# A change to a kernel

A Trainium2 kernel in raw Bass. Each change is traced through the code before it is run; then its result is given, and at the end why.

## The inputs

From the reference program:

~~~python
kernel_name = 'mk_adaln_d1_jaxref_r4_e579e9'
~~~

The reference program's inputs, by name, type and shape:

~~~text
L0_attn_x: float32 [4, 2048, 256]
L0_attn_w_in: float32 [768, 256]
L0_attn_kernel_offsets: float32 [16, 16]
L0_attn_kernel_amplitudes: float32 [16, 16]
L0_attn_kernel_sharpness: float32 [16, 16]
L0_ffn_w_gate: float32 [704, 256]
L0_ffn_w_up: float32 [704, 256]
L0_ffn_w_down: float32 [256, 704]
L0_c: float32 [4, 256]
L0_wmod: float32 [256, 1536]
~~~

## The kernel

This version passes the check below. Parts that the changes do not touch are left out, as marked.

~~~python
import concourse.bass as bass
from concourse import mybir
from contextlib import ExitStack
P = 128
HD = 16
BLOCK = 16
VW = 32
CH = 512
PARTS = 3
Q_PARTS = (0, 0, 1, 1, 0, 2)
K_PARTS = (0, 1, 0, 1, 2, 0)
STACK = len(Q_PARTS) * HD
SHIFT_ROWS = 2
LO_SCALE = 2.0 ** 11
def adaln_block_kernel(nc, x_in, w_in, offs, amps, sharp, w_gate, w_up, w_down, c_in, wmod, out):
    fp32, bf16, fp16, i32 = mybir.dt.float32, mybir.dt.bfloat16, mybir.dt.float16, mybir.dt.int32
    ALU, ACT, AX = mybir.AluOpType, mybir.ActivationFunctionType, mybir.AxisListType
    B, L, D = x_in.shape
    H, KG = offs.shape
    FF = w_gate.shape[0]
    NT = L // P
    NC = L // CH
    TPC = CH // P
# ... lines 24 to 27 left out
    GW = G2 // P
# ... lines 29 to 41 left out
    with ctx:
        def sem(name):
            return ctx.enter_context(nc.semaphore(name))
        def held(stack):
            return lambda name, shape, dt: stack.enter_context(nc.sbuf_tensor(name, shape, dt))
        def psum(stack):
            return lambda name, shape, dt: stack.enter_context(nc.psum_tensor(name, shape, dt))
        START = 2
        ready = lambda i: i + START + 1
        free2 = lambda i: i + START - 1
        free1 = lambda i: i + START
        def chain(eng, done, base):
            count = [0]
            def link(ins):
                count[0] += 1
                ins.then_inc(done, 1)
                eng.wait_ge(done, base + count[0])
                return count[0]
            return link
# ... lines 61 to 66 stand in the diff
        ln_tmp = keep("ln_tmp", [P, 5, T], fp32)
        rstd = keep("rstd", [P, T], fp32)
        nmr = keep("nmr", [P, T], fp32)
        wguT = keep("wguT", [P, FC, 2 * FF], fp32)
        wdT = keep("wdT", [P, FT, D], fp32)
        def ln_statistics(dve, link, s_var, s_sqrt, turn):
# ... lines 73 to 79 left out
            nc.vector.scalar_tensor_tensor(out=var, in0=sq, scalar=0.25, in1=m2,
                                           op0=ALU.mult, op1=ALU.add).then_inc(s_var, 1)
# ... lines 82 to 98 left out
        with ExitStack() as st:
# ... lines 100 to 109 left out
            s_xin = sem("s_xin")
            s_win = sem("s_win")
            s_small = sem("s_small")
            s_consts = sem("s_consts")
            s_pool1 = sem("s_pool1")
            s_dve1 = sem("s_dve1")
            s_silu = sem("s_silu")
            s_rep = sem("s_rep")
            s_modp = sem("s_modp")
            s_modr = sem("s_modr")
            s_grel = sem("s_grel")
            s_gexp = sem("s_gexp")
            s_gout = sem("s_gout")
            s_var = sem("s_var")
# ... lines 124 to 130 stand in the diff
            s_fte = sem("s_fte")
            s_fload = sem("s_fload")
            s_fq = sem("s_fq")
            with ExitStack() as st1:
                sb1, ps1 = held(st1), psum(st1)
                NG = H * KG
                rel_i = sb1("rel_i", [P, GW], i32)
                rel = sb1("rel", [P, GW], fp32)
                par = sb1("par", [P, 3, NG], fp32)
                bump = sb1("bump", [P, NG, GW], fp32)
                bump2 = sb1("bump2", [P, NG, GW], fp32)
# ... lines 142 to 147 stand in the diff
                    @block.sync
                    def _(sp):
                        with sp.Fori(0, B) as b:
                            for q in range(NC):
                                sp.dma_start(X[:, bass.ds(b * NT + q * TPC, TPC), :],
                                             x_in[bass.ds(b, 1), q * CH:(q + 1) * CH, :].rearrange(
                                                 "a (t p) d -> p (a t) d", p=P)).then_inc(s_xin, 16)
                    @block.scalar
                    def _(act):
                        act.dma_start(par[:, 0, :], offs.rearrange("h k -> (h k)").partition_broadcast(P)).then_inc(s_small, 16)
                        act.dma_start(par[:, 1, :], sharp.rearrange("h k -> (h k)").partition_broadcast(P)).then_inc(s_small, 16)
                        act.dma_start(par[:, 2, :], amps.rearrange("h k -> (h k)").partition_broadcast(P)).then_inc(s_small, 16)
                        with nc.allow_non_contiguous_dma(reason="1024 values of c"):
                            for f in range(FC):
                                act.dma_start(c_raw[:, f, :], c_in[:, f * P:(f + 1) * P].rearrange(
                                    "b p -> p b")).then_inc(s_small, 16)
                        act.dma_start(w_raw[:], w_in.rearrange("(t p) d -> p t d", p=P)).then_inc(s_win, 16)
                        act.dma_start(wmod_sb[:], wmod.rearrange("(f p) n -> p f n", p=P)).then_inc(s_win, 16)
                        act.wait_ge(s_small, (3 + FC) * 16)
                        nc.scalar.activation(c_act[:], c_raw[:], ACT.Silu).then_inc(s_silu, 1)
                        for t in range(3 * D // P):
                            act.wait_ge(s_wt, t + 1)
                            nc.scalar.copy(winT[:, :, t * P:(t + 1) * P], pt[t % 2][:, :, 0:P]).then_inc(s_wte, 1)
                        act.wait_ge(s_grel, 1)
                        nc.scalar.activation(bump2[:], bump[:], ACT.Exp).then_inc(s_gexp, 1)
                        act.wait_ge(s_var, 1)
                        nc.scalar.activation(ln_tmp[:, 1, :], ln_tmp[:, 4, :], ACT.Sqrt).then_inc(s_sqrt, 1)
                    @block.gpsimd
                    def _(pool):
                        nc.gpsimd.memset(ident[:], 0.0)
                        nc.gpsimd.memset(revid[:], 0.0)
                        nc.gpsimd.iota(rel_i[:], pattern=[[1, GW]], base=-(L - 1), channel_multiplier=GW).then_inc(s_pool1, 1)
                        pool.wait_ge(s_pool1, 1)
                        nc.gpsimd.affine_select(out=ident[:], in_=ident[:], compare_op=ALU.not_equal, fill=1.0,
                                                base=0, pattern=[[-1, P]], channel_multiplier=1)
                        nc.gpsimd.affine_select(out=revid[:], in_=revid[:], compare_op=ALU.not_equal, fill=1.0,
                                                base=-(P - 1), pattern=[[1, P]], channel_multiplier=1).then_inc(s_consts, 1)
                    @block.vector
                    def _(dve):
                        link = chain(dve, s_dve1, 0)
                        dve.wait_ge(s_silu, 1)
                        nc.vector.tensor_copy(c_rep[:], c_act[:].unsqueeze(3).broadcast_to((P, FC, B, P))).then_inc(s_rep, 1)
# ... lines 190 to 194 left out
                        wide = lambda k: par[:, k, :].unsqueeze(2).broadcast_to((P, NG, GW))
                        link(nc.vector.tensor_tensor(bump[:], wide(0), rel[:].unsqueeze(1).broadcast_to((P, NG, GW)), ALU.subtract))
                        link(nc.vector.tensor_tensor(bump2[:], bump[:], wide(1), ALU.mult))
                        nc.vector.tensor_tensor(bump[:], bump2[:], bump[:], ALU.mult).then_inc(s_grel, 1)
                        dve.wait_ge(s_gexp, 1)
                        link(nc.vector.tensor_tensor(bump[:], bump2[:], wide(2), ALU.mult))
# ... lines 201 to 207 stand in the diff
                                dve.wait_ge(s_modp, k + 1)
                                src, dst = pm[k % 2][:, 0, 0:D], mod_row[:, slot, b, :]
                                if fix == "as is":
                                    nc.vector.tensor_copy(dst, src).then_inc(s_modr, 1)
                                elif fix == "one more":
                                    nc.vector.tensor_scalar_add(dst, src, 1.0).then_inc(s_modr, 1)
                                else:
# ... lines 215 to 221 left out
                                    nc.vector.tensor_tensor(dst, sgn[:, 0:D], dst, ALU.mult).then_inc(s_modr, 1)
                                k += 1
                        for piece in range(2):
                            for f in range(FC):
                                dve.wait_ge(s_modp, k + 1)
                                src, dst = pm[k % 2][:, 0, 0:B], mod_col[:, piece, f, :]
                                nc.vector.tensor_scalar_add(dst, src, float(piece)).then_inc(s_modr, 1)
                                k += 1
                        dve.wait_ge(s_xin, 16 * B * NC)
# ... lines 231 to 235 left out
                        dve.wait_ge(s_modr, 4 * B + 2 * FC + T // 2)
                        ln_statistics(dve, link, s_var, s_sqrt, 1)
                    @block.tensor
                    def _(pe):
# ... lines 240 to 259 left out
                        for piece in range(2):
                            for fo in range(FC):
                                pe.wait_ge(s_modr, k - 1)
                                for f in range(FC):
                                    last = nc.tensor.matmul(pm[k % 2][:, 0, 0:B],
                                                            wmod_sb[:, f, piece * D + fo * P:piece * D + (fo + 1) * P],
                                                            c_act[:, f, :], start=(f == 0), stop=(f == FC - 1))
# ... lines 267 to 278 stand in the diff
                DN = 2 * FT * D
                f_raw = sb1("f_raw", [P, FR], fp32)
                f_q = sb1("f_q", [P, FR], fp32)
                f_xn = sb1("f_xn", [P, FR], fp32)
                f_tmp = sb1("f_tmp", [P, FR], fp32)
                f_max = sb1("f_max", [P, FR // BLOCK], fp32)
# ... lines 285 to 296 left out
                with nc.Block() as block:
                    @block.sync
                    def _(sp):
                        sp.wait_ge(s_fz, 1)
                        for which, w in enumerate((w_gate, w_up)):
                            at = which * FT * D
                            full = FT - 1 if FTAIL < P else FT
                            sp.dma_start(f_raw[:, at:at + full * D].rearrange("p (t d) -> p t d", d=D),
                                         w[0:full * P, :].rearrange("(t p) d -> p t d", p=P)).then_inc(s_fload, 16)
                            if FTAIL < P:
                                sp.dma_start(f_raw[0:FTAIL, at + full * D:at + FT * D], w[full * P:FF, :]).then_inc(s_fload, 16)
                        sp.dma_start(f_raw[:, DN:].rearrange("p (t d) -> p t d", d=FF),
                                     w_down.rearrange("(t p) d -> p t d", p=P)).then_inc(s_fload, 16)
                    @block.vector
                    def _(dve):
                        link = chain(dve, s_fdve, 0)
                        nc.vector.memset(f_raw[:], 0.0).then_inc(s_fz, 1)
                        dve.wait_ge(s_fload, 16 * (5 if FTAIL < P else 3))
                        quantise(link, f_raw[:], f_q[:], f_max[:], f_inv[:], f_xn[:], f_tmp[:])
                        dve.sem_inc(s_fq, 1)
                    @block.tensor
                    def _(pe):
                        pe.wait_ge(s_fq, 1)
                        for k, job in enumerate(jobs):
                            if k >= 2:
                                pe.wait_ge(s_fte, k - 1)
                            for f, (src, rows, cols, dst) in enumerate(job):
                                last = nc.tensor.transpose(pf[k % 2][0:cols, f, 0:rows], src, ident[0:rows, 0:rows])
                            last.then_inc(s_ft, 1)
                    @block.scalar
                    def _(act):
                        for k, job in enumerate(jobs):
                            act.wait_ge(s_ft, k + 1)
                            for f, (src, rows, cols, dst) in enumerate(job):
                                last = nc.scalar.copy(dst, pf[k % 2][0:cols, f, 0:rows])
                            last.then_inc(s_fte, 1)
            with ExitStack() as st1:
                sb1, ps1 = held(st1), psum(st1)
# ... lines 335 to 343 left out
                s_hn, s_tp, s_hT, s_v, s_vsb = (sem(n) for n in ("s_hn", "s_tp", "s_hT", "s_v", "s_vsb"))
                s_qk, s_hi, s_rest, s_mid, s_lo = (sem(n) for n in ("s_qk", "s_hi", "s_rest", "s_mid", "s_lo"))
                s_part = [sem(f"s_part{i}") for i in range(2)]
                s_vst = [sem(f"s_vst{i}") for i in range(2)]
                with nc.Block() as block:
                    @block.vector
                    def _(dve):
                        dve.sem_inc(s_rest, START)
                        with dve.Fori(0, B) as b:
                            for q in range(NC):
                                g, u = b * NC + q, q % 2
                                dve.wait_ge(s_tp, free2(g))
# ... lines 356 to 361 left out
                                for m in range(NU):
                                    i = g * NU + m
                                    dve.wait_ge(s_hi, i + 1)
                                    nc.vector.scalar_tensor_tensor(
                                        out=rest[:, m % 2, :], in0=pqk[m % 2][:, :], scalar=(HD ** -0.5 if m < FC else 1.0),
                                        in1=part[:, m % 2, 0, :], op0=ALU.mult, op1=ALU.subtract).then_inc(s_rest, 1)
# ... lines 368 to 371 left out
                    def _(pe):
                        pe.sem_inc(s_tp, START)
                        pe.sem_inc(s_v, START)
                        with pe.Fori(0, B) as b:
                            for q in range(NC):
                                g, u = b * NC + q, q % 2
                                pe.wait_ge(s_hn, g + 1)
                                pe.wait_ge(s_hT, free1(g))
# ... lines 380 to 386 left out
                                pe.wait_ge(s_hT, ready(g))
                                for m in range(NU):
                                    is_k = m >= FC
                                    col = (0 if is_k else 2 * D) + (m % FC) * P
                                    pe.wait_ge(s_rest, free2(g * NU + m))
# ... lines 392 to 395 left out
                                pe.wait_ge(s_vsb, free1(g))
# ... lines 397 to 402 left out
                    def _(act):
# ... lines 404 to 408 left out
                        with act.Fori(0, B) as b:
                            for q in range(NC):
                                g, u = b * NC + q, q % 2
                                act.wait_ge(s_tp, ready(g))
                                act.wait_ge(s_v, free2(g))
# ... lines 414 to 419 left out
                                for m in range(NU):
# ... lines 421 to 423 left out
                                    nc.scalar.mul(part[:, m % 2, 0, :], pqk[m % 2][:, :],
                                                  HD ** -0.5 if m < FC else 1.0).then_inc(s_hi, 1)
                                    act.wait_ge(s_rest, ready(i))
                                    nc.scalar.copy(part[:, m % 2, 1, :], rest[:, m % 2, :]).then_inc(s_mid, 1)
                                act.wait_ge(s_v, ready(g))
# ... lines 429 to 431 left out
                    def _(sp):
                        with sp.Fori(0, B) as b:
                            for q in range(NC):
                                g, u = b * NC + q, q % 2
                                rq = NC - 1 - q
                                for m in range(NU):
                                    scr, at = (q_scr, q) if m < FC else (k_scr, rq)
                                    sp.wait_ge(s_lo, g * NU + m + 1)
                                    f = m % FC
                                    sp.dma_start(scr[bass.ds(b, 1), :, f * P:(f + 1) * P, at * CH:(at + 1) * CH].rearrange(
                                        "a s p c -> p (a s) c"), part[:, m % 2, :, :]).then_inc(s_part[m % 2], 16)
                                sp.wait_ge(s_vsb, ready(g))
                                sp.dma_start(v_scr[bass.ds(b, 1), rq * TPC:(rq + 1) * TPC, :, :].rearrange(
                                    "a t p d -> p (a t) d"), vsb[:, u, :, :]).then_inc(s_vst[u], 16)
                        for i in range(2):
                            sp.wait_ge(s_part[i], 16 * (B * NC * (NU // 2) + 1))
                            sp.wait_ge(s_vst[i], 16 * (B * NC // 2 + 1))
        LEAD = 2
        QUAD = 4
# ... lines 451 to 456 stand in the diff
            max_tab = sb("max_tab", [P, TW], fp16)
            q_st = sb("q_st", [P, 2, L], bf16)
            k_st = sb("k_st", [P, 2, L], bf16)
            v_st = sb("v_st", [P, 2, NT, VW], fp32)
            probs = sb("probs", [P, 2 * QUAD, CH], fp32)
            accT = sb("accT", [P, 2, CH], fp32)
            half_out = sb("half_out", [P, 2, HW], bf16)
            half_max = sb("half_max", [P, 2, TPC, 2], fp32)
# ... lines 465 to 501 stand in the diff
                    pool.wait_ge(s_setup, 1)
                    nc.gpsimd.memset(v_st[:, :, :, HD:HD + 1], 1.0).then_inc(s_setup, 1)
                    pool.wait_ge(s_setup, 2)
                    nc.gpsimd.memset(k_st[STACK:STACK + SHIFT_ROWS, :, :], 1.0)
            with nc.Block() as block:
                @block.sync
                def _(sp):
                    def load_tables(h):
                        for part_no in range(2):
                            sp.dma_start(bias_tab[:, h % 2, part_no, :] if isinstance(h, int) else
                                         bias_tab[:, bass.ds(h % 2, 1), part_no, :].rearrange("p a y -> p (a y)"),
                                         bass.AP(g_scr, (part_no * H + h) * G2, [[1, P], [1, TW]])).then_inc(s_tab, 16)
                    def load_item(h, b, u):
                        for scr, rows, order in ((q_scr, q_st, Q_PARTS), (k_scr, k_st, K_PARTS)):
                            for blk, pt_no in enumerate(order):
                                sp.dma_start(rows[blk * HD:(blk + 1) * HD, u, :],
                                             scr[b, pt_no, bass.ds(h * HD, HD), :]).then_inc(s_stack[u], 16)
                        sp.dma_start(v_st[:, u, :, 0:HD], v_scr[b, :, :, bass.ds(h * HD, HD)].rearrange(
                            "t p d -> p t d")).then_inc(s_stack[u], 16)
                    def store_shift(i, pr, u, c):
                        sp.wait_ge(s_shT, ready(i))
                        for r in range(SHIFT_ROWS):
                            sp.dma_start(q_st[STACK + r:STACK + r + 1, u, c * CH:(c + 1) * CH].rearrange(
                                "a (t p) -> a t p", p=P), shiftT[r * TPC:(r + 1) * TPC, pr, :]).then_inc(s_shrow[pr], 16)
                    def head(h, last):
                        for b in range(B):
# ... lines 528 to 532 left out
                            if not (last and b + 2 >= B):
                                sp.wait_ge(s_log, ready((h * B + b + 1) * NC * NT - 1))
                                sp.wait_ge(s_pv, ready((h * B + b + 1) * NC * NQ - 1))
# ... lines 536 to 539 left out
                    for pr in range(2):
                        sp.sem_inc(s_shrow[pr], 16 * SHIFT_ROWS)
# ... lines 542 to 549 left out
                def _(pe):
                    def max_tile(i, u, c, k):
                        rows = q_st[0:STACK, u, c * CH + k * P:c * CH + (k + 1) * P]
                        for hf in range(2):
                            n = (i * TPC + k) * 2 + hf
                            pe.wait_ge(s_ttr, free2(n))
                            for x in range(HB):
                                at = hf * HW + x * CH
                                last = nc.tensor.matmul(p_max[:, hf, x * CH:(x + 1) * CH], rows,
                                                        k_st[0:STACK, u, at:at + CH], start=True, stop=True)
                            last.then_inc(s_mx, 1)
                    def max_loads(turn, u):
                        pe.wait_ge(s_stack[u], 16 * LOADS * (turn + 1))
# ... lines 563 to 584 stand in the diff
                        if j == 0:
                            pe.wait_ge(s_acc, free1(i))
                        for g in range(QUAD):
                            kt = j * QUAD + g
# ... lines 589 to 599 stand in the diff
                            n = np_ * 2 + u
                            hs = (np_ // (B // 2)) % 2
                            for c in range(NC):
                                i = n * NC + c
                                begins = kind == "first" and u == 0 and c == 0
                                more = kind != "last" or u * NC + c < 2 * NC - LEAD
                                follows = kind != "last" or u * NC + c < 2 * NC - 1
# ... lines 607 to 614 stand in the diff
                                        values_quad(i - 1, u if c else 1 - u, NQ - 1)
                                    if j == 1:
# ... lines 617 to 623 stand in the diff
                                        for k in range(j * TPQ, (j + 1) * TPQ):
                                            max_tile(i + LEAD, mu, mc, k)
                    for s in (s_mx, s_shp, s_log, s_pv, s_po):
                        pe.sem_inc(s, START)
                    max_loads(0, 0)
                    for k in range(TPC):
                        max_tile(0, 0, 0, k)
                    shift_rows(0, 0, True)
                    for k in range(TPC):
                        max_tile(1, 0, 1, k)
                    pair(0, "first")
                    with pe.Fori(1, N // 2 - 1) as np_:
# ... lines 636 to 642 stand in the diff
                        act.wait_ge(s_pv, free2(i * NQ + j))
                        for kt in range(j * QUAD, (j + 1) * QUAD):
                            act.wait_ge(s_log, ready(i * NT + kt))
# ... lines 646 to 652 stand in the diff
                            for c in range(NC):
                                i = (np_ * 2 + u) * NC + c
                                begins = kind == "first" and u == 0 and c == 0
                                for j in range(NQ):
                                    exp_quad(i, j)
# ... lines 658 to 667 left out
                def _(dve):
                    def row_tiles(i, pr, c, ks):
                        for k in ks:
                            for hf in range(2):
                                n = (i * TPC + k) * 2 + hf
                                at = c * CH + k * P + hf * HW
                                dve.wait_ge(s_mx, ready(n))
                                dve.wait_ge(s_ttr, free2(n))
                                dve.sem_inc(s_turn, 1)
                                nc.vector.tensor_tensor_reduce(
                                    out=half_out[:, hf, :], in0=p_max[:, hf, :], in1=max_tab[:, at:at + HW], scale=1.0,
                                    scalar=-3.0e38, op0=ALU.add, op1=ALU.max,
                                    accum_out=half_max[:, pr, k, hf:hf + 1]).then_inc(s_ttr, 1)
                    def shift_parts(i, pr, base):
                        link = chain(dve, s_adve, base)
                        dve.wait_ge(s_ttr, ready((i + 1) * TPC * 2 - 1))
                        link(nc.vector.tensor_tensor(row_max[:, pr, :], half_max[:, pr, :, 0], half_max[:, pr, :, 1], ALU.max))
                        dve.wait_ge(s_shp, free2(i))
                        link(nc.vector.tensor_single_scalar(shift[:, pr, 0, :], row_max[:, pr, :], -1.0, ALU.mult))
                        nc.vector.scalar_tensor_tensor(out=shift[:, pr, 1, :], in0=row_max[:, pr, :], scalar=-1.0,
                                                       in1=shift[:, pr, 0, :], op0=ALU.mult, op1=ALU.subtract).then_inc(s_sh, 1)
                    def copy_shift(i, pr, turn):
# ... lines 690 to 702 stand in the diff
                        src = bias_tab[:, h % 2, 0, :] if isinstance(h, int) else bias_tab[:, bass.ds(h % 2, 1), 0, :].rearrange("p a y -> p (a y)")
                        nc.vector.tensor_copy(max_tab[:, :], src).then_inc(s_maxtab, 1)
                    def pair(np_, kind):
                        for u in range(2):
                            n = np_ * 2 + u
                            for c in range(NC):
                                i = n * NC + c
                                begins = kind == "first" and u == 0 and c == 0
                                more = kind != "last" or u * NC + c < 2 * NC - LEAD
                                follows = kind != "last" or u * NC + c < 2 * NC - 1
                                mc, ahead = (c + LEAD) % NC, (c + LEAD) // NC
                                if more and mc == 0:
                                    table(i + LEAD, (n + ahead) // B)
                                    dve.wait_ge(s_maxtab, n + ahead + 1)
                                for j in range(NQ):
# ... lines 718 to 724 stand in the diff
                                    shift_parts(i + LEAD, c % 2, 2 * (i + LEAD))
                    for s in (s_ttr, s_sh, s_on, s_shT):
                        dve.sem_inc(s, START)
                    table(0, 0)
                    dve.wait_ge(s_maxtab, 1)
                    for i in range(LEAD):
                        row_tiles(i, i % 2, i, range(TPC))
                        shift_parts(i, i % 2, 2 * i)
                        if i == 0:
                            copy_shift(0, 0, 0)
                    pair(0, "first")
# ... lines 736 to 742 stand in the diff
                    with pool.Fori(0, H) as h:
# ... lines 744 to 750 stand in the diff
                                rows = X[:, bass.ds(b * NT + c * TPC, TPC), bass.ds(h * HD, HD)]
                                nc.gpsimd.tensor_tensor(rows, rows, o_g[:, pr, :, :], ALU.add).then_inc(s_xup, 1)
        with ExitStack() as st:
            sb, ps = held(st), psum(st)
            h0 = sb("h0", [P, 2, D], fp32)
# ... lines 756 to 780 left out
            (s_h0, s_h1, s_h2, s_xq, s_xt, s_xqT, s_gu, s_gs, s_hh, s_hq, s_ht, s_hqT,
             s_dn, s_fo, s_fg, s_res, s_fdv, s_bns, s_var2, s_sqrt2, s_adv, s_bdv) = (sem(n) for n in names)
            s_out = [sem(f"s_out{i}") for i in range(2)]
            row = lambda ap: ap.rearrange("p a d -> p (a d)")
            with nc.Block() as block:
                @block.vector
                def _(dve):
                    with dve.Fori(0, T // 2) as t2:
                        for u in range(2):
                            last = nc.vector.bn_stats(row(ln_stat[:, bass.ds(t2 * 2 + u, 1), :]), row(X[:, bass.ds(t2 * 2 + u, 1), :]))
                        last.then_inc(s_bns, 1)
                    dve.wait_ge(s_bns, T // 2)
                    ln_statistics(dve, chain(dve, s_fdv, 0), s_var2, s_sqrt2, 1)
                @block.scalar
                def _(act):
                    act.wait_ge(s_var2, 1)
                    nc.scalar.activation(ln_tmp[:, 1, :], ln_tmp[:, 4, :], ACT.Sqrt).then_inc(s_sqrt2, 1)
# ... lines 798 to 806 left out
            with nc.Block() as block:
                @block.scalar
                def _(act):
                    def turn(t, u, has):
                        if has(2):
                            act.wait_ge(s_h1, free2(t + 2))
                            nc.scalar.activation(h0[:, u, :], row(X[:, bass.ds(t + 2, 1), :]), ACT.Identity,
                                                 bias=nmr[:, bass.ds(t + 2, 1)], scale=rstd[:, bass.ds(t + 2, 1)]).then_inc(s_h0, 1)
                        if has(0):
                            act.wait_ge(s_gu, ready(t))
                            act.wait_ge(s_hh, free2(t))
                            nc.scalar.activation(gs[:, u], p_gu[:, 0:2, 0:HALF], ACT.Silu).then_inc(s_gs, 1)
                        if has(1):
                            act.wait_ge(s_xt, ready(t + 1))
                            act.wait_ge(s_gu, free2(t + 1))
                            nc.scalar.copy(xqT[:, 1 - u], p_xt[:, 0:D].rearrange("p (f c) -> p f c", f=FC)).then_inc(s_xqT, 1)
                        if has(-1):
                            v = 1 - u
                            act.wait_ge(s_ht, ready(t - 1))
                            act.wait_ge(s_dn, free2(t - 1))
# ... lines 827 to 830 left out
                            act.wait_ge(s_dn, ready(t - 1))
                            act.wait_ge(s_fg, free2(t - 1))
# ... lines 833 to 837 left out
                def _(pool):
                    def turn(t, u, has):
                        if has(2):
                            b = (t + 2) // NT
                            pool.wait_ge(s_h0, ready(t + 2))
                            nc.gpsimd.tensor_tensor(h1[:, u, :], h0[:, u, :], row(mod_row[:, CB, bass.ds(b, 1), :]), ALU.mult).then_inc(s_h1, 1)
                            pool.wait_ge(s_h1, ready(t + 2))
                            pool.wait_ge(s_xq, free2(t + 2))
                            nc.gpsimd.tensor_tensor(h2[:, u, :], h1[:, u, :], row(mod_row[:, SB, bass.ds(b, 1), :]), ALU.add).then_inc(s_h2, 1)
                        if has(-1):
                            v, b = 1 - u, (t - 1) // NT
                            pool.wait_ge(s_fo, ready(t - 1))
                            nc.gpsimd.tensor_tensor(fg[:, v, :], fo[:, v, :], row(mod_row[:, GB, bass.ds(b, 1), :]), ALU.mult).then_inc(s_fg, 1)
                            pool.wait_ge(s_fg, ready(t - 1))
                            pool.wait_ge(s_out[v], 16 * ((t - 1) // 2 + 1))
                            nc.gpsimd.tensor_tensor(res[:, v, :], fg[:, v, :], row(X[:, bass.ds(t - 1, 1), :]), ALU.add).then_inc(s_res, 1)
                    for s in (s_h1, s_h2, s_fg, s_res):
                        pool.sem_inc(s, START)
                    for v in range(2):
                        pool.sem_inc(s_out[v], 16)
                    tiles(pool, turn)
                @block.vector
                def _(dve):
# ... lines 861 to 881 left out
                def _(pe):
# ... lines 883 to 917 left out
                def _(sp):
                    with sp.Fori(0, B) as b:
                        for k in range(NT):
                            sp.wait_ge(s_res, ready(b * NT + k))
                            sp.dma_start(out[bass.ds(b, 1), k * P:(k + 1) * P, :].rearrange("a p d -> (a p) d"),
                                         res[:, k % 2, :]).then_inc(s_out[k % 2], 16)
                    for v in range(2):
                        sp.wait_ge(s_out[v], 16 * (T // 2 + 1))
# ... lines 926 to 943 left out
~~~

## The check

Each version is built for the chip and then run in the instruction-level simulator with its race detector on. The run must end, and the outputs must be finite and agree with the reference within bounds. A version can fail by a data race, a semaphore race, a deadlock, NaN or inf, wrong values, a read of memory that it has not written, or a refusal by the build. The simulator fills memory that was never written with NaN and refuses most reads of bytes that still belong to an earlier tile.

## Change 1, to the kernel above

~~~diff
--- before.py
+++ after.py
@@ -61,6 +61,7 @@
         keep = held(ctx)
         X = keep("X", [P, T, D], fp32)
         ident = keep("ident", [P, P], fp32)
+        live = keep("live", [1, H * NC], i32)
         mod_row = keep("mod_row", [P, 4, B, D], fp32)
         GA, SB, CB, GB = range(4)
         ln_stat = keep("ln_stat", [P, T, 6], fp32)
@@ -124,7 +125,7 @@
             s_sqrt = sem("s_sqrt")
             s_wt = sem("s_wt")
             s_wte = sem("s_wte")
-            s_gst = sem("s_gst")
+            s_gst, s_gmt, s_gmd, s_gm = (sem(n) for n in ("s_gst", "s_gmt", "s_gmd", "s_gm"))
             s_fz = sem("s_fz")
             s_fdve = sem("s_fdve")
             s_ft = sem("s_ft")
@@ -142,6 +143,12 @@
                 gval = sb1("gval", [P, H, GW], fp32)
                 glo = sb1("glo", [P, H, GW], fp32)
                 gpart = sb1("gpart", [P, 2, H, GW], fp16)
+                g_abs = sb1("g_abs", [P, H], fp32)
+                g_row = sb1("g_row", [H, P], fp32)
+                g_win = sb1("g_win", [H, NC, NT], fp32)
+                g_bit = sb1("g_bit", [H, NT], fp32)
+                g_word = sb1("g_word", [H, NC], fp32)
+                g_live = sb1("g_live", [H, NC], i32)
                 pm = [ps1(f"pm{i}", [P, 2, CH], fp32) for i in range(2)]
                 pt = [ps1(f"pt{i}", [P, 2, CH], fp32) for i in range(2)]
                 with nc.Block() as block:
@@ -201,7 +208,9 @@
                         link(nc.vector.tensor_reduce(gval[:], bump[:].rearrange("p (h k) w -> p h w k", k=KG), AX.X, ALU.add))
                         link(nc.vector.tensor_copy(gpart[:, 0], gval[:]))
                         link(nc.vector.tensor_tensor(glo[:], gval[:], gpart[:, 0], ALU.subtract))
-                        nc.vector.tensor_single_scalar(gpart[:, 1], glo[:], LO_SCALE, ALU.mult).then_inc(s_gout, 1)
+                        link(nc.vector.tensor_single_scalar(gpart[:, 1], glo[:], LO_SCALE, ALU.mult))
+                        nc.vector.tensor_reduce(g_abs[:], gpart[:].rearrange("p a h w -> p h a w"), AX.XY, ALU.max,
+                                                apply_absolute_value=True).then_inc(s_gout, 1)
                         k = 0
                         for b in range(B):
                             for slot, (piece, fix) in enumerate(((2, "gain"), (3, "as is"), (4, "one more"), (5, "gain"))):
@@ -267,12 +276,32 @@
                                 last.then_inc(s_modp, 1)
                                 k += 1
                 with nc.Block() as block:
+                    @block.tensor
+                    def _(pe):
+                        nc.tensor.transpose(pt[0][0:H, 0, 0:P], g_abs[:], ident[:]).then_inc(s_gmt, 1)
+                    @block.vector
+                    def _(dve):
+                        link = chain(dve, s_gmd, 0)
+                        for kt in range(NT):
+                            nc.vector.memset(g_bit[:, kt:kt + 1], float(2 ** kt))
+                        dve.wait_ge(s_gmt, 1)
+                        link(nc.vector.tensor_copy(g_row[:], pt[0][0:H, 0, 0:P]))
+                        for c in range(NC):
+                            window = bass.AP(g_row, c * CH // GW, [[P, H], [P // GW, NT], [1, (P + CH) // GW]])
+                            last = nc.vector.tensor_reduce(g_win[:, c, :], window, AX.X, ALU.max)
+                        link(last)
+                        link(nc.vector.tensor_single_scalar(g_win[:], g_win[:], 0.0, ALU.is_gt))
+                        link(nc.vector.tensor_tensor(g_win[:], g_win[:], g_bit[:].unsqueeze(1).broadcast_to((H, NC, NT)), ALU.mult))
+                        link(nc.vector.tensor_reduce(g_word[:], g_win[:], AX.X, ALU.add))
+                        nc.vector.tensor_copy(g_live[:], g_word[:]).then_inc(s_gm, 1)
+                with nc.Block() as block:
                     @block.sync
                     def _(sp):
                         for part in range(2):
                             sp.dma_start(g_scr[part].rearrange("h (p w) -> p h w", w=GW),
                                          gpart[:, part]).then_inc(s_gst, 16)
-                        sp.wait_ge(s_gst, 32)
+                        sp.dma_start(live[:].rearrange("a (h c) -> a h c", c=NC), g_live[:]).then_inc(s_gst, 16)
+                        sp.wait_ge(s_gst, 48)
             with ExitStack() as st1:
                 sb1, ps1 = held(st1), psum(st1)
                 FR = 2 * FT * D + FC * FF
@@ -451,6 +480,7 @@
         NQ = NT // QUAD
         TPQ = TPC // NQ if TPC >= NQ else 1
         STEPS = N * NC
+        OT = TPC // 2
         with ExitStack() as st:
             sb, ps = held(st), psum(st)
             bias_tab = sb("bias_tab", [P, 2, 2, TW], fp16)
@@ -465,37 +495,33 @@
             row_max = sb("row_max", [P, 2, TPC], fp32)
             shift = sb("shift", [P, 2, SHIFT_ROWS, TPC], bf16)
             shiftT = sb("shiftT", [SHIFT_ROWS * TPC, 2, P], bf16)
-            den = sb("den", [P, 2, TPC], fp32)
+            den = sb("den", [P, 2, OT], fp32)
+            o_sum = sb("o_sum", [P, 2, OT, HD + 1], fp32)
             o_n = sb("o_n", [P, 2, TPC, HD], fp32)
             o_g = sb("o_g", [P, 2, TPC, HD], fp32)
             ident_bf = sb("ident_bf", [P, P], bf16)
             ident16 = sb("ident16", [P, 2, P], fp16)
-            fold = sb("fold", [P, VW], fp32)
             p_max = ps("p_max", [P, 2, HW], fp32)
             p_log = [ps(f"p_log{i}", [P, CH], fp32) for i in range(2)]
             p_acc = ps("p_acc", [P, CH], fp32)
             p_misc = ps("p_misc", [P, CH], fp32)
-            p_out = p_misc[:, 0:TPC * VW].rearrange("p (t w) -> p t w", w=VW)
+            p_out = p_misc[:, 0:OT * P].rearrange("p (t g w) -> p t g w", g=QUAD, w=VW)
             p_sh = p_misc[0:SHIFT_ROWS * TPC, CH // 2:CH // 2 + P // 2].bitcast(bf16)
-            s_setup, s_setdve = sem("s_setup"), sem("s_setdve")
+            s_setup = sem("s_setup")
             s_tab = sem("s_tab")
             s_stack = [sem(f"s_stack{i}") for i in range(2)]
             s_mx, s_ttr, s_sh, s_shp, s_shT = (sem(n) for n in ("s_mx", "s_ttr", "s_sh", "s_shp", "s_shT"))
             s_shrow = [sem(f"s_shrow{i}") for i in range(2)]
-            s_adve, s_den, s_maxtab, s_turn = sem("s_adve"), sem("s_den"), sem("s_maxtab"), sem("s_turn")
+            s_adve, s_den, s_maxtab, s_turn, s_norm = (sem(n) for n in ("s_adve", "s_den", "s_maxtab", "s_turn", "s_norm"))
             s_log, s_exp, s_pv, s_acc, s_po, s_on, s_xg, s_xup = (
                 sem(n) for n in ("s_log", "s_exp", "s_pv", "s_acc", "s_po", "s_on", "s_xg", "s_xup"))
             LOADS = len(Q_PARTS) + len(K_PARTS) + 1
             with nc.Block() as block:
                 @block.vector
                 def _(dve):
-                    link = chain(dve, s_setdve, 0)
                     nc.vector.tensor_copy(ident_bf[:], ident[:])
                     nc.vector.tensor_copy(ident16[:, 0], ident[:])
                     nc.vector.tensor_single_scalar(ident16[:, 1], ident[:], 1.0 / LO_SCALE, ALU.mult)
-                    link(nc.vector.tensor_tensor(fold[:], ident[:, 0:VW], ident[:, VW:2 * VW], ALU.add))
-                    link(nc.vector.tensor_tensor(fold[:], fold[:], ident[:, 2 * VW:3 * VW], ALU.add))
-                    link(nc.vector.tensor_tensor(fold[:], fold[:], ident[:, 3 * VW:4 * VW], ALU.add))
                 @block.gpsimd
                 def _(pool):
                     nc.gpsimd.memset(v_st[:, :, :, HD:], 0.0).then_inc(s_setup, 1)
@@ -563,22 +589,26 @@
                     def shift_rows(i, pr, begins):
                         pe.wait_ge(s_sh, ready(i))
                         if not begins:
-                            pe.wait_ge(s_on, free1(i - 2))
+                            pe.wait_ge(s_on, ready(2 * (i - 2) - 1))
                         pe.wait_ge(s_shT, free1(i))
                         nc.tensor.transpose(p_sh, shift[:, pr, :, :].rearrange(
                             "p r t -> p (r t)"), ident_bf[:]).then_inc(s_shp, 1)
-                    def logits_quad(i, u, c, j, hs):
+                    def logits_quad(i, u, c, j, hs, word):
                         for kt in range(j * QUAD, (j + 1) * QUAD):
                             n = i * NT + kt
                             bank = p_log[kt % 2][:, :]
+                            keys = k_st[0:STACK + SHIFT_ROWS, u, kt * P:(kt + 1) * P]
+                            queries = q_st[0:STACK + SHIFT_ROWS, u, c * CH:(c + 1) * CH]
+                            y = kt * P + c * CH
                             pe.wait_ge(s_exp, free2(n))
-                            nc.tensor.matmul(bank, k_st[0:STACK + SHIFT_ROWS, u, kt * P:(kt + 1) * P],
-                                             q_st[0:STACK + SHIFT_ROWS, u, c * CH:(c + 1) * CH], start=True, stop=False)
-                            y = kt * P + c * CH
-                            for part_no in range(2):
-                                tab = bias_tab[:, bass.ds(hs, 1), part_no, y:y + CH].rearrange("p a y -> p (a y)")
-                                last = nc.tensor.matmul(bank, ident16[:, part_no], tab, start=False, stop=part_no == 1)
-                            last.then_inc(s_log, 1)
+                            with pe.If((word >> kt) & 1):
+                                nc.tensor.matmul(bank, keys, queries, start=True, stop=False)
+                                for part_no in range(2):
+                                    tab = bias_tab[:, bass.ds(hs, 1), part_no, y:y + CH].rearrange("p a y -> p (a y)")
+                                    last = nc.tensor.matmul(bank, ident16[:, part_no], tab, start=False, stop=part_no == 1)
+                                last.then_inc(s_log, 1)
+                            with pe.Else():
+                                nc.tensor.matmul(bank, keys, queries, start=True, stop=True).then_inc(s_log, 1)
                     def values_quad(i, u, j):
                         n = i * NQ + j
                         pe.wait_ge(s_exp, ready(n * QUAD + QUAD - 1))
@@ -589,11 +619,12 @@
                             last = nc.tensor.matmul(p_acc[g * VW:(g + 1) * VW, :], v_st[:, u, kt, :], probs[:, kt % (2 * QUAD), :],
                                                     start=(j == 0), stop=(j == NQ - 1), tile_position=(0, g * VW))
                         last.then_inc(s_pv, 1)
-                    def out_rows(i, pr):
+                    def out_rows(i, pr, r):
                         pe.wait_ge(s_acc, ready(i))
-                        pe.wait_ge(s_on, free1(i))
-                        for k in range(TPC):
-                            last = nc.tensor.matmul(p_out[:, k, :], accT[:, pr, k * P:(k + 1) * P], fold[:], start=True, stop=True)
+                        pe.wait_ge(s_on, free1(2 * i + r))
+                        for k in range(OT):
+                            t = r * OT + k
+                            last = nc.tensor.transpose(p_misc[:, k * P:(k + 1) * P], accT[:, pr, t * P:(t + 1) * P], ident[:])
                         last.then_inc(s_po, 1)
                     def pair(np_, kind):
                         for u in range(2):
@@ -607,8 +638,9 @@
                                 mc, ahead = (c + LEAD) % NC, (c + LEAD) // NC
                                 mu = (u + ahead) % 2
                                 pe.wait_ge(s_shrow[c % 2], 16 * SHIFT_ROWS * (n * (NC // 2) + c // 2 + 2))
+                                word = pe.value_load(live[0:1, bass.ds((np_ // (B // 2)) * NC + c, 1)], min_val=0, max_val=2 ** NT - 1)
                                 for j in range(NQ):
-                                    logits_quad(i, u, c, j, hs)
+                                    logits_quad(i, u, c, j, hs, word)
                                     if j > 0:
                                         values_quad(i, u, j - 1)
                                     elif not begins:
@@ -617,7 +649,11 @@
                                         if follows:
                                             shift_rows(i + 1, (c + 1) % 2, begins)
                                         if not begins:
-                                            out_rows(i - 1, (c + 1) % 2)
+                                            out_rows(i - 1, (c + 1) % 2, 0)
+                                            if NQ < 3:
+                                                out_rows(i - 1, (c + 1) % 2, 1)
+                                    if j == 2 and not begins:
+                                        out_rows(i - 1, (c + 1) % 2, 1)
                                     if more:
                                         if j == 0 and mc == 0:
                                             max_loads(np_ + (u + ahead) // 2, mu)
@@ -636,7 +672,8 @@
                         pair(np_, "middle")
                     pair(N // 2 - 1, "last")
                     values_quad(STEPS - 1, 1, NQ - 1)
-                    out_rows(STEPS - 1, (NC - 1) % 2)
+                    for r in range(2):
+                        out_rows(STEPS - 1, (NC - 1) % 2, r)
                 @block.scalar
                 def _(act):
                     def exp_quad(i, j):
@@ -646,7 +683,7 @@
                             nc.scalar.activation(probs[:, kt % (2 * QUAD), :], p_log[kt % 2][:, :], ACT.Exp).then_inc(s_exp, 1)
                     def copy_acc(i, pr):
                         act.wait_ge(s_pv, ready(i * NQ + NQ - 1))
-                        act.wait_ge(s_po, free2(i))
+                        act.wait_ge(s_po, free2(2 * i - 1))
                         nc.scalar.copy(accT[:, pr, :], p_acc[:, :]).then_inc(s_acc, 1)
                     def pair(np_, kind):
                         for u in range(2):
@@ -690,13 +727,18 @@
                         dve.wait_ge(s_shp, ready(i))
                         dve.wait_ge(s_shrow[pr], 16 * SHIFT_ROWS * (turn + 1))
                         nc.vector.tensor_copy(shiftT[:, pr, :], p_sh).then_inc(s_shT, 1)
-                    def normalise(i, pr):
-                        dve.wait_ge(s_po, ready(i))
-                        dve.wait_ge(s_xup, free2(i))
-                        nc.vector.reciprocal(den[:, pr, :], p_out[:, :, HD]).then_inc(s_den, 1)
-                        dve.wait_ge(s_den, i + 1)
-                        nc.vector.tensor_tensor(o_n[:, pr, :, :], p_out[:, :, 0:HD],
-                                                den[:, pr, :].unsqueeze(2).broadcast_to((P, TPC, HD)), ALU.mult).then_inc(s_on, 1)
+                    def normalise(i, pr, r):
+                        n = 2 * i + r
+                        dve.wait_ge(s_po, ready(n))
+                        if r == 0:
+                            dve.wait_ge(s_xup, free2(i))
+                        nc.vector.tensor_reduce(o_sum[:, r], p_out[:, :, :, 0:HD + 1].rearrange("p t g w -> p t w g"),
+                                                AX.X, ALU.add).then_inc(s_on, 1)
+                        dve.wait_ge(s_on, ready(n))
+                        nc.vector.reciprocal(den[:, r, :], o_sum[:, r, :, HD]).then_inc(s_den, 1)
+                        dve.wait_ge(s_den, n + 1)
+                        nc.vector.tensor_tensor(o_n[:, pr, r * OT:(r + 1) * OT, :], o_sum[:, r, :, 0:HD],
+                                                den[:, r, :].unsqueeze(2).broadcast_to((P, OT, HD)), ALU.mult).then_inc(s_norm, 1)
                     def table(i, h):
                         dve.wait_ge(s_tab, 32 * (h + 1))
                         dve.wait_ge(s_ttr, i * TPC * 2 + START)
@@ -718,7 +760,11 @@
                                     if more:
                                         row_tiles(i + LEAD, c % 2, mc, range(j * TPQ, (j + 1) * TPQ))
                                     if j == 1 and not begins:
-                                        normalise(i - 1, (c + 1) % 2)
+                                        normalise(i - 1, (c + 1) % 2, 0)
+                                        if NQ < 3:
+                                            normalise(i - 1, (c + 1) % 2, 1)
+                                    if j == 2 and not begins:
+                                        normalise(i - 1, (c + 1) % 2, 1)
                                     if j == 1 and follows:
                                         copy_shift(i + 1, (c + 1) % 2, n * (NC // 2) + (c + 1) // 2)
                                 if more:
@@ -736,7 +782,8 @@
                     with dve.Fori(1, N // 2 - 1) as np_:
                         pair(np_, "middle")
                     pair(N // 2 - 1, "last")
-                    normalise(STEPS - 1, (NC - 1) % 2)
+                    for r in range(2):
+                        normalise(STEPS - 1, (NC - 1) % 2, r)
                 @block.gpsimd
                 def _(pool):
                     pool.sem_inc(s_xup, START)
@@ -744,7 +791,7 @@
                         with pool.Fori(0, B) as b:
                             for c in range(NC):
                                 i, pr = (h * B + b) * NC + c, c % 2
-                                pool.wait_ge(s_on, ready(i))
+                                pool.wait_ge(s_norm, 2 * (i + 1))
                                 gate = mod_row[:, GA, bass.ds(b, 1), bass.ds(h * HD, HD)].broadcast_to((P, TPC, HD))
                                 nc.gpsimd.tensor_tensor(o_g[:, pr, :, :], o_n[:, pr, :, :], gate, ALU.mult).then_inc(s_xg, 1)
                                 pool.wait_ge(s_xg, i + 1)
~~~

### Trace

1. The hunks in order.
- New SBUF `live` [1, H*NC] i32.
- New semaphores `s_gmt`, `s_gmd`, `s_gm`.
- Six small SBUF tiles, `g_abs` to `g_live`.
- The `gpart[:, 1]` write gets a link; `s_gout` moves to an abs-max reduce into `g_abs`.
- New block: transpose into `pt[0]`, VectorE builds bit words; a third DMA fills `live`; `s_gst` wait 48.
- `OT = TPC // 2` = 2.
- `den` reshaped, `o_sum` added, `fold` and `s_setdve` removed, `p_out` becomes `p_misc[:, 0:256]`, `s_norm` added.
- `shift_rows` gets a new `s_on` wait; `logits_quad` branches on `word`.
- `out_rows` does two transposes per half r.
- `value_load` of `live`.
- `out_rows` r=0 at j=1, r=1 at j=2; the tail does both.
- `copy_acc` gets a new `s_po` wait.
- `normalise` per half, placed likewise; tail likewise.
- Pool waits on `s_norm`.

2. Sizes. G2 and TW are set in lines left out. PSUM holds `p_max`, two `p_log`, `p_acc` and `p_misc`; with HW = L/2 that is all 8 banks at L=2048. The trace uses L=2048 (NT=16, NC=4, NQ=4, TPQ=1), the size the j==2 branch serves, and notes the NQ<3 case. The reads `y:y + CH` over 128 shifted rows need 2L−1 table values, so G2=2L and GW=32.

3. Does `window` leave `g_row`? The offset is 16c, the step 4 per kt, the length 20. For c=0, kt=0 it covers 0..19; for c=3, kt=15 it covers 108..127, inside P=128. A tile reads table indices y..y+638, which are source partitions y/32..y/32+19, exactly that window. A zero bit means both fp16 parts are zero there, so the `Else` matmul with `start=True, stop=True` gives the same sum. The word is at most 65535, exact in fp32.

4. Writers before readers in the new block. `g_abs` is written in the previous block. `g_row` follows `dve.wait_ge(s_gmt, 1)`. The `g_bit` memsets precede three linked instructions on the VectorE queue, which the Trainium skill ("PSUM — Partial Sum Buffer") calls strict FIFO. The transpose goes SBUF to PSUM in fp32, and VectorE reads one PSUM input. The DMA puts 16 partitions × 4 words into one partition's row. Three DMAs × 16 = 48, and only the full count is awaited. `live` has landed before that block ends. About the builder's handling of `value_load` and `If` on this engine the Trainium skill does not say.

5. Removed setup. The three links guarded only `fold`, which has no reader left. The three remaining instructions write `ident_bf`, `ident16[:, 0]` and `ident16[:, 1]`, which are disjoint. Both branches of `logits_quad` increment `s_log` once, so its count is unchanged.

6. Counts, with n = 2i+r. `s_po` and `s_on` start at 2 and reach n+3 after item n.
- `out_rows` waits `s_on >= n+2`, the reduce n−1, which frees columns 0:256. For n=0 it needs 2, the preset.
- `normalise` waits `s_po >= n+3`, its own transposes.
- `copy_acc(i)` waits `s_po >= 2i`, item 2i−3 = (i−2, r=1), the last reader of `accT[:, pr]`. For i=1 it needs 2; for i=2 it needs 4, item 1.
- Pool waits `s_norm >= 2(i+1)` from 0, both halves of i.
- `o_n` is rewritten only after `s_xup >= free2(i)` at r=0, and r=1 follows it in the queue.
- `o_sum[:, r]` and `den[:, r]` are reused at n+2, behind the waits on `s_on` and `s_den` of item n+1.
All of these agree.

7. Values of the new output path. The transpose turns `accT` [(g w), token] into [token, (g w)]. The reduce over g adds the four groups as `fold` did, and column HD is the denominator.

8. A cycle of waits? VectorE at j=2 needs `s_mx` for k=2, issued after `out_rows(i-1, 1)`. That needs the reduce of (i−1, 0) from VectorE's j=1, which needs only `out_rows(i-1, 0)`. The chain runs forward.

9. The bank `p_misc` is [P, 512] fp32, one 2 KiB bank. It holds `p_out` (columns 0:256, all partitions) and `p_sh` (columns 256:320, partitions 0..7). The Trainium skill ("PSUM — Partial Sum Buffer") states that a TensorE write and a VectorE read in one bank × quadrant collide even at disjoint columns. Each TensorE write must therefore be ordered against each VectorE read.
- `shift_rows(i+1)` waits `ready(2(i-1)-1)`, the reduce of (i−2, 1), and `s_shT >= free1(i+1)`, which is `copy_shift(i)`. Closed.
- `out_rows(i-1, 0)` waits on the reduce of (i−2, 1), which VectorE runs after `copy_shift(i)`. `copy_shift(i+1)` comes after `dve.wait_ge(s_po, ready(n))`. Closed on both sides.

10. `out_rows(i-1, 1)` against `copy_shift(i+1)`, step i=1. VectorE at j=1 runs `row_tiles` k=1, then `normalise(0, ·, 0)`, whose reduce takes `s_on` to 3. Then `copy_shift(2)` runs `tensor_copy(shiftT[:, pr, :], p_sh)`, incrementing `s_shT` to 5. TensorE at j=2 runs `out_rows(0, ·, 1)` with waits `s_acc >= 3` and `s_on >= free1(1) = 3`. The reduce alone meets the second.
Does an earlier TensorE wait cover the copy? The last `s_shT` wait was `free1(2) = 4`, which is `copy_shift(1)`. The last `max_tile` was k=1, waiting on the `s_ttr` of k=0 tiles from VectorE's j=0. `logits_quad` and `values_quad` wait on `s_exp`, and `exp_quad` waits only on `s_pv` and `s_log`.
Does the copy wait for these transposes? Its waits are `s_shp`, `s_shrow` and the earlier `s_po >= 3`, none of which counts item 1. So the transposes into partitions 0..31 of the bank and the read of `p_sh` are unordered. In the passing code every `out_rows` write preceded `normalise`, hence the copy; the split breaks that.

11. Other trips. A middle step such as i=100 has the same gap: `s_on >= 201` against `copy_shift(101)`. At i=0 no `out_rows` runs. At the last step `follows` is false, so there is no copy, and the tail's halves are ordered by `s_on`. With NQ<3 both halves precede the copy on VectorE and the gap would not exist. ScalarE's lines 658 to 667 are left out.

12. Weighing. Counts, bounds and values close, and no wait cycle appears. A refusal over the new `value_load` and `If` would come earlier, but no printed line shows one. The missing order of step 10 stands on every step from i=1 when NQ is 4. The forecast is a PSUM bank conflict in `p_misc` between `out_rows(0, ·, 1)` and `copy_shift(2)`, reported as a data race.

Verdict before the run: it fails with a data race (chance of passing: 24 in 100).

### Result

The version failed with a data race.

~~~text
PsumBankConflict: PSUM bank conflict (core 0): PE WRITE(p_misc) and the earlier DVE READ(p_misc) both use PSUM bank 7, partitions 0-31, and nothing orders them: the earlier instruction is DVE instruction #447 and engine PE is only synchronized with DVE instructions through #444.
Prior Instruction I-19839 : DVE TensorCopy wait:S[s_shrow0]>=64 out=[dt.bfloat16@shiftT_set:[[256, 8], [1, 128]]] in=[dt.bfloat16@p_misc_set+512:[[1024, 8], [1, 128]]]  update:S[s_shT]++1
Current Instruction I-4376 :  PE Matmult wait:S[s_on]>=3 out=[dt.float32@p_misc_set:[[512, 128], [1, 128]]] in=[dt.float32@ident_set:[[128, 128], [1, 128]], dt.float32@accT_set+256:[[1024, 128], [1, 128]]] start_tensor_calc=True stop_tensor_calc=True is_transpose=True tile_size=(128, 128) tile_position=(0, 0) 
~~~

## Trying a fix

Step 10 found it. DVE #447, the `s_shrow0` >= 64 TensorCopy, is `copy_shift(2)`; the PE transpose I-4376, waiting only `s_on` >= 3, belongs to `out_rows(0, 0, 1)`. PE knows DVE through #444. It needs the copy's `s_shT` = 5, only where j is 2 and a copy follows.

~~~diff
--- before.py
+++ after.py
@@ -654,4 +654,6 @@
                                                 out_rows(i - 1, (c + 1) % 2, 1)
                                     if j == 2 and not begins:
+                                        if follows:
+                                            pe.wait_ge(s_shT, ready(i + 1))
                                         out_rows(i - 1, (c + 1) % 2, 1)
                                     if more:
~~~

`copy_shift(i + 1)` raises `s_shT` to i + 4, exactly `ready(i + 1)`, so its read precedes the second-half transposes. Its own inputs come from TensorE's j=1 work, already issued, so no cycle appears; `follows` spares the last step, which has no copy. The next increment needs `shift_rows(i + 2)`, after this wait. The remaining risk is a later fault in the branches, the new output values or left-out lines, which looks small. Chance of passing: 88 in 100.

The patched version passed the check.

The run confirms that the added wait orders the second-half transposes after the copy; it was not run on a chip. It cures the fault. It gives up the overlap of that copy with the second-half transposes and with what TensorE issues after them, since the wait stands in TensorE's own stream. "Its own inputs come from TensorE's j=1 work" is incomplete: the copy also waits for `s_shrow` DMAs, at a count that TensorE awaited in step i-1. The `NQ < 3` lines are idle here and went untested.

## Why change 1 failed

The rule comes from the Trainium skill ("PSUM — Partial Sum Buffer"): a TensorE write and a VectorE read in one bank and quadrant collide even at disjoint columns, so on a chip the collision error and wrong data would be expected wherever the two overlap in time (not run). In the passing kernel all writes of `out_rows` came before `normalise`'s `s_po` wait, which precedes the copy.

The trace in hindsight. Step 10 decided it. Step 12's "every step from i=1" is too wide, since by step 11 the last step has no copy. Step 8's "needs only `out_rows(i-1, 0)`" is too narrow: before that reduce VectorE also waits for the `s_mx` of k=1 and for `s_xup`. Neither needs `out_rows(i-1, 1)`, so the chain still runs forward. Step 2 inferred G2, which is set in a left-out line, and with it GW; bank 7 and the `j == 2` transpose at `accT_set+256` fit NQ = 4, while the value of G2 stays unshown. Step 10's claim that nothing else ties TensorE to the copy rested partly on ScalarE's left-out lines, flagged in step 11; the message confirms it. The doubt in steps 4 and 12 over `value_load` and `If` is settled for the build, which accepted both, and for the simulator, where the patched version passed; their behaviour on the chip is not run.

To carry over. When a change splits a TensorE write into a PSUM bank that also holds another tile and moves part of it later, check the moved part against each VectorE or ScalarE access, read or write, of that bank and quadrant, disjoint columns included. A wait on the reader of its own columns does not cover a read that the other engine issues after it.
